# A change to a kernel

A Trainium2 kernel in raw Bass. Each change is traced through the code before it is run; then its result is given, and at the end why.

## The inputs

From the reference program:

~~~python
kernel_name = 'mk_seq_postln_d1_jaxref_r4_0f82a4'
~~~

The reference program's inputs, by name, type and shape:

~~~text
L0_attn_x: float32 [16, 512, 256]
L0_attn_w_q: float32 [256, 256]
L0_attn_w_k: float32 [256, 256]
L0_attn_w_v: float32 [256, 256]
L0_attn_w_o: float32 [256, 256]
L0_ffn_W_base: float32 [256, 256]
L0_ffn_b_base: float32 [256]
L0_ffn_W_enc: float32 [8, 256, 64]
L0_ffn_b_enc: float32 [8, 64]
L0_ffn_W_dec: float32 [8, 64, 256]
L0_ffn_b_dec: float32 [8, 256]
L0_ffn_W_down: float32 [8, 256, 64]
L0_ffn_b_down: float32 [8, 64]
L0_ffn_W_up: float32 [8, 64, 256]
L0_ffn_b_up: float32 [8, 256]
L0_ffn_connected_idx: int32 [8]
~~~

## The kernel

This version passes the check below. Parts that the changes do not touch are left out, as marked.

~~~python
from contextlib import ExitStack
import numpy as np
import concourse.bass as bass
from concourse import mybir
ACT = mybir.ActivationFunctionType
ALU = mybir.AluOpType
AX_X = mybir.AxisListType.X
F32 = mybir.dt.float32
BF16 = mybir.dt.bfloat16
I32 = mybir.dt.int32
P = 128
B, S, E = 16, 512, 256
H, HD = 16, 16
N, HE, R = 8, 64, 64
TT = S // P
EC = E // P
HC = P // HD
SLOTS = 16
GROUP = 4
KPARTS = ("hi", "hi", "mid", "hi", "lo", "mid")
QPARTS = ("hi", "mid", "hi", "lo", "hi", "mid")
PART = {"hi": 0, "mid": 1, "lo": 2}
STACK = len(KPARTS) * HD
MROWS = 2
BLOCKS = N * HE // P
GW = E + 1 + P
EPS = 1e-5
WAYS = 2
LAGS = 5
STACK_INC = 16 * 2 * len(KPARTS)
def nth(b, per, k):
    return b * per + (k + 1)
def build(nc, x, xT, wqT, wkT, wvT, woT, W_base, b_base, encT, b_enc, W_dec, decT, b_dec, b_decT,
          W_down, b_down, W_up, b_up, cidx, cosT, sinT, ident, iota, halves, out):
    with ExitStack() as ctx:
        def sb(name, shape, dt=F32):
            return ctx.enter_context(nc.sbuf_tensor(name, shape, dt))
        def psum(name, shape):
            return ctx.enter_context(nc.psum_tensor(name, shape, F32))
        def sem(name):
            return ctx.enter_context(nc.semaphore(name))
# ... lines 42 to 47 left out
        wstat = sb("wstat", [P, BLOCKS, GW])
        cos = sb("cos", [P, S])
        sin = sb("sin", [P, S])
        idn = sb("idn", [P, P])
        iot = sb("iot", [1, 2, N])
# ... lines 53 to 60 left out
        xt = sb("xt", [P, 2, EC, S])
        rope_a = sb("rope_a", [P, S])
        rope_b = sb("rope_b", [P, S])
        rope = sb("rope", [P, S])
        rem = sb("rem", [P, S])
        parts = sb("parts", [P, 2, 2, 3, S], BF16)
# ... lines 67 to 76 left out
        xres = sb("xres", [P, TT, E])
        res1 = sb("res1", [P, TT, E])
        bn1 = sb("bn1", [P, TT, 6])
        mv1 = sb("mv1", [P, TT, 2])
        ve1 = sb("ve1", [P, TT])
        rstd1 = sb("rstd1", [P, TT])
        x1 = sb("x1", [P, TT, E + 1])
        x1T = sb("x1T", [P, EC, S])
        xsum = sb("xsum", [P, EC, 2])
# ... lines 86 to 94 left out
        midT = sb("midT", [R + 1, S])
        res2 = sb("res2", [P, TT, E])
        bn2 = sb("bn2", [P, TT, 6])
        mv2 = sb("mv2", [P, TT, 2])
        ve2 = sb("ve2", [P, TT])
        rstd2 = sb("rstd2", [P, TT])
        ps_s = psum("ps_s", [P, 2, S])
        ps_m = psum("ps_m", [P, 2, S])
        ps_o = psum("ps_o", [P, S])
        ps_a = psum("ps_a", [P, S])
        ps_b = psum("ps_b", [P, S])
        ps_c = psum("ps_c", [P, S])
        const_in = sem("const_in")
        setup_pe = sem("setup_pe")
        setup_pool = sem("setup_pool")
        setup_dve = sem("setup_dve")
        sp_passed = sem("sp_passed")
        dve_passed = sem("dve_passed")
        xt_in = sem("xt_in")
        xres_in = sem("xres_in")
        stack_in = [sem("stack_in0"), sem("stack_in1")]
        mrow_in = [sem("mrow_in0"), sem("mrow_in1")]
        adapter_in = sem("adapter_in")
        out_st = [sem("out_st0"), sem("out_st1")]
        qk_mm = sem("qk_mm")
        v_mm = sem("v_mm")
        s_mm = sem("s_mm")
        m_mm = sem("m_mm")
        mt_mm = sem("mt_mm")
        pv_mm = sem("pv_mm")
        ot_mm = sem("ot_mm")
        yt_mm = sem("yt_mm")
        wo_mm = sem("wo_mm")
        x1t_mm = sem("x1t_mm")
        enc_mm = sem("enc_mm")
        stat_mm = sem("stat_mm")
        loss_mm = sem("loss_mm")
        down_mm = sem("down_mm")
        fin_mm = sem("fin_mm")
        rope_rd = sem("rope_rd")
        rope_st = sem("rope_st")
        mx_rd = sem("mx_rd")
        mt_st = sem("mt_st")
        y_st = sem("y_st")
        ln1_st = sem("ln1_st")
        x1_st = sem("x1_st")
        stat_rd = sem("stat_rd")
        pick_st = sem("pick_st")
        mid_st = sem("mid_st")
        ln2_st = sem("ln2_st")
        out_rd = sem("out_rd")
        v_st = sem("v_st")
        exp_st = sem("exp_st")
        o_st = sem("o_st")
        yt_st = sem("yt_st")
        x1t_st = sem("x1t_st")
        h_st = sem("h_st")
        hi_st = sem("hi_st")
        mid_part_st = sem("mid_part_st")
        rem_st = sem("rem_st")
        split = sem("split")
        rstd1_st = sem("rstd1_st")
        rstd2_st = sem("rstd2_st")
        wdec_tmp = hh[:, :, 0:E]
        bdec_tmp = hh[:, :, E:2 * E]
        decT_tmp = x1T
        brow_tmp = y[0:1, :, :].rearrange("p t e -> p (t e)")
        bdec_row = oT[0:1, :, :].rearrange("p g s -> p (g s)").rearrange("p (n e) -> p n e", n=N)
        BW = N * HE + E
        bpart_tmp = yT[0:1, :, :].rearrange("p c s -> p (c s)")
        def exists(b):
            return not isinstance(b, int) or 0 <= b < B
        def tok(t):
            return slice(P * t, P * (t + 1))
        def run(eng, step):
            first, last = LAGS, B - 1
            for it in range(first):
                step(it, it % WAYS)
            with eng.Fori(first, last - WAYS + 1, WAYS) as it:
                nc.disable_value_cache = True
                for w in range(WAYS):
                    eng.get_value_cache().barrier()
                    step(it + w if w else it, (first + w) % WAYS)
            nc.disable_value_cache = False
            for it in range(last, B + LAGS - 1):
                step(it, it % WAYS)
        block = ctx.enter_context(nc.Block())
        @block.sync
        def _(sp):
            n = [0]
            def wait(sem, value):
                sp.wait_ge(sem, value)
                if not isinstance(value, int):
                    sp.sem_inc(sp_passed, 1)
            def const(dst, src):
                sp.dma_start(dst, src).then_inc(const_in, 16)
                n[0] += 1
            def by_chunk(w):
                return w.rearrange("(c p) n -> p c n", p=P)
            const(wq[:, :, :], by_chunk(wqT))
            const(wk[:, :, :], by_chunk(wkT))
            const(cos[:, :], cosT)
            const(sin[:, :], sinT)
            const(wv[:, :, :], by_chunk(wvT))
            const(idn[:, :], ident)
# ... lines 200 to 215 left out
            def stack_chunk(b, par, c):
                wait(split, nth(b, 4, 2 * c + 1))
                if exists(b - 2):
                    wait(s_mm, nth(b - 2, 64, 32 * c + 31))
                for t in range(len(KPARTS)):
                    rows = slice(HD * t, HD * (t + 1))
                    heads = slice(HC * c, HC * (c + 1))
                    sp.dma_start(qs[rows, par, heads, :], parts[:, c, 0, PART[QPARTS[t]], :]
                                 ).then_inc(stack_in[c], 16)
                    sp.dma_start(ks[rows, par, heads, :], parts[:, c, 1, PART[KPARTS[t]], :]
                                 ).then_inc(stack_in[c], 16)
            def max_rows(b, par, c):
                wait(mt_st, nth(b, 4, 2 * c + 1))
                if exists(b - 2):
                    wait(s_mm, nth(b - 2, 64, 32 * c + 31))
                for k in range(MROWS):
                    sp.dma_start(qs[STACK + k:STACK + k + 1, par, HC * c:HC * (c + 1), :],
                                 mneg[:, c, k, :]).then_inc(mrow_in[c], 16)
            def store(b, j):
                wait(out_rd, nth(b, 4, 2 * j + 1))
                sp.dma_start(out[b].rearrange("(t p) e -> p t e", p=P)[:, 2 * j:2 * j + 2, :],
                             res2[:, 2 * j:2 * j + 2, :]).then_inc(out_st[j], 16)
            def load_x(b, par):
                sp.dma_start(xt[:, par, :, :], by_chunk(xT[b])).then_inc(xt_in, 16)
            def adapter(b):
# ... lines 241 to 251 left out
                sp.dma_start(wup[R:R + 1, :], b_up[bass.ds(a, 1), :]).then_inc(adapter_in, 16)
            def step(it, par):
                b0, b1, b2, b3, b4 = it, it - 1, it - 2, it - 3, it - 4
                for s in range(SLOTS):
                    if s == 0 and exists(b3):
                        if exists(b3 - 1):
                            wait(ln1_st, nth(b3 - 1, 10, 5))
                        sp.dma_start(xres[:, :, :], x[b3].rearrange("(t p) e -> p t e", p=P)
                                     ).then_inc(xres_in, 16)
                    if s == 1 and exists(b4):
                        adapter(b4)
                    if s == 3 and exists(b2):
                        max_rows(b2, par, 1)
                    if s in (6, 9) and exists(b4):
                        store(b4, (s - 6) // 3)
                    if s == 8 and exists(b0):
                        stack_chunk(b0, par, 0)
                    if s == 10 and exists(b1):
                        max_rows(b1, 1 - par, 0)
                    if s == 12 and exists(b0) and exists(b0 + 1):
                        if exists(b1):
                            wait(v_mm, nth(b1, 2, 1))
                        load_x(b0 + 1, 1 - par)
                    if s == 15 and exists(b0):
                        stack_chunk(b0, par, 1)
            load_x(0, 0)
            run(sp, step)
            for j in range(2):
                wait(out_st[j], 16 * B)
        @block.gpsimd
        def _(pool):
            nc.gpsimd.memset(vs[:, :, :, :, HD:32], 1.0).then_inc(setup_pool, 1)
            pool.wait_ge(setup_pool, 1)
            nc.gpsimd.memset(mhalf[:, :], -0.5).then_inc(setup_pool, 1)
            pool.wait_ge(setup_pool, 2)
            nc.gpsimd.memset(ks[STACK:STACK + MROWS, :, :, :], 1.0).then_inc(setup_pool, 1)
            pool.wait_ge(setup_pool, 3)
            def inv_std(b, j, var, ve, rstd, done):
                pool.wait_ge(var, nth(b, 10, 5 * j + 4))
                nc.gpsimd.tensor_tensor(rstd[:, 2 * j:2 * j + 2], ve[:, 2 * j:2 * j + 2],
                                        mhalf[:, :], ALU.pow).then_inc(done, 1)
            def remainder(b, n):
                pool.wait_ge(hi_st, nth(b, 4, n))
                if n or exists(b - 1):
                    pool.wait_ge(split, nth(b, 4, n - 1))
                nc.gpsimd.tensor_tensor(rem[:, :], rope[:, :], parts[:, n // 2, n % 2, 0, :],
                                        ALU.subtract).then_inc(rem_st, 1)
            def low_part(b, n):
                pool.wait_ge(mid_part_st, nth(b, 4, n))
                nc.gpsimd.tensor_tensor(parts[:, n // 2, n % 2, 2, :], rem[:, :],
                                        parts[:, n // 2, n % 2, 1, :],
                                        ALU.subtract).then_inc(split, 1)
            def step(it, par):
                b0, b3, b4 = it, it - 3, it - 4
                for s in range(SLOTS):
                    if s - 1 in ROTATE and exists(b0):
                        low_part(b0, ROTATE.index(s - 1))
                    if s in (6, 7) and exists(b3):
                        inv_std(b3, s - 6, ln1_st, ve1, rstd1, rstd1_st)
                    if s in (5, 7) and exists(b4):
                        inv_std(b4, (s - 5) // 2, ln2_st, ve2, rstd2, rstd2_st)
                    if s in ROTATE and exists(b0):
                        remainder(b0, ROTATE.index(s))
            run(pool, step)
        @block.scalar
        def _(act):
            def copy(dst, src, **kw):
                return nc.scalar.activation(dst, src, ACT.Copy, **kw)
            def exp(b, par, s, j):
                k = 4 * s + j
                act.wait_ge(s_mm, nth(b, 64, k))
                if s >= 2:
                    act.wait_ge(pv_mm, nth(b, 16, s - 2))
                elif exists(b - 1):
                    act.wait_ge(pv_mm, nth(b - 1, 16, 14 + s))
                nc.scalar.activation(pr[:, s % 2, j, :], ps_s[:, k % 2, :], ACT.Exp,
                                     scale=float(HD) ** -0.5).then_inc(exp_st, 1)
            def store_o(b, g):
                act.wait_ge(pv_mm, nth(b, 16, 4 * g + 3))
                if exists(b - 1):
                    act.wait_ge(ot_mm, nth(b - 1, 4, 3))
                copy(oT[:, g, :], ps_o[:, :]).then_inc(o_st, 1)
            def store_v(b, par, j):
                act.wait_ge(v_mm, nth(b, 2, j))
                if exists(b - 2):
                    act.wait_ge(pv_mm, nth(b - 2, 16, 15))
                copy(vs[:, par, 2 * j:2 * j + 2, :, 0:HD],
                     ps_a[:, :].rearrange("p (t h d) -> p t h d", t=2, h=H)).then_inc(v_st, 1)
            def store_yt(b, j):
                act.wait_ge(yt_mm, nth(b, 2, j))
                if exists(b - 1):
                    act.wait_ge(wo_mm, nth(b - 1, 2, 1))
                copy(yT[:, :, 2 * P * j:2 * P * (j + 1)],
                     ps_a[:, :].rearrange("p (c s) -> p c s", c=EC)).then_inc(yt_st, 1)
            def store_x1t(b, j):
                act.wait_ge(x1t_mm, nth(b, 2, j))
                if exists(b - 1):
                    act.wait_ge(fin_mm, nth(b - 1, 2, 1))
                for c in range(EC):
                    copy(x1T[:, c, 2 * P * j:2 * P * (j + 1)], ps_c[:, 2 * P * c:2 * P * (c + 1)],
                         accum_out=xsum[:, c, j:j + 1]).then_inc(x1t_st, 1)
            def store_h(b, t, bank):
                act.wait_ge(enc_mm, nth(b, 4, t))
                if exists(b - 1):
                    act.wait_ge(stat_mm, nth(b - 1, 4, 3))
                nc.scalar.activation(hh[:, t, :], bank[:, :], ACT.Relu).then_inc(h_st, 1)
            def high_part(b, n):
                act.wait_ge(rope_st, nth(b, 4, n))
                if exists(b - 1):
                    act.wait_ge(stack_in[n // 2], STACK_INC * b)
                copy(parts[:, n // 2, n % 2, 0, :], rope[:, :]).then_inc(hi_st, 1)
            def middle_part(b, n):
                act.wait_ge(rem_st, nth(b, 4, n))
                copy(parts[:, n // 2, n % 2, 1, :], rem[:, :]).then_inc(mid_part_st, 1)
            def step(it, par):
                b0, b1, b2, b3 = it, it - 1, it - 2, it - 3
                for s in range(SLOTS):
                    if exists(b2):
                        exp(b2, par, s, 0)
                    if exists(b3):
                        if s in (8, 9):
                            store_x1t(b3, s - 8)
                        if s in (9, 10, 11, 12):
                            store_h(b3, s - 9, ps_c if s == 11 else ps_b)
                    if exists(b2):
                        for j in range(1, GROUP):
                            exp(b2, par, s, j)
                    if s == 0 and exists(b3):
                        store_o(b3, 3)
                    if s in (4, 8, 12) and exists(b2):
                        store_o(b2, s // 4 - 1)
                    if s in (4, 5) and exists(b3):
                        store_yt(b3, s - 4)
                    if s in (10, 11) and exists(b1):
                        store_v(b1, 1 - par, s - 10)
                    if s - 1 in ROTATE and exists(b0):
                        middle_part(b0, ROTATE.index(s - 1))
                    if s in ROTATE and exists(b0):
                        high_part(b0, ROTATE.index(s))
            act.wait_ge(setup_dve, SETUP_DVE)
            act.wait_ge(setup_pool, 3)
            run(act, step)
        @block.vector
        def _(dve):
            n = [0]
            def setup(ins):
                ins.then_inc(setup_dve, 1)
                n[0] += 1
            def seen():
                dve.wait_ge(setup_dve, n[0])
            setup(nc.vector.memset(bias3[:, :], 0.0))
            setup(nc.vector.memset(ones3[:, :], 1.0))
            setup(nc.vector.memset(one1[:, :], 1.0))
            setup(nc.vector.memset(x1[:, :, E:E + 1], 1.0))
            setup(nc.vector.memset(midT[R:R + 1, :], 1.0))
            setup(nc.vector.memset(wstat[:, :, E:GW], 0.0))
            dve.wait_ge(const_in, 16 * CONSTS)
            seen()
            for lo_, hi_ in ((0, S), (S, BW)):
                w = hi_ - lo_
                src = brow_tmp[:, lo_:hi_]
                b16 = bpart_tmp[:, 0:S // 2].bitcast(BF16)[:, 0:w]
                setup(nc.vector.tensor_copy(b16, src))
                setup(nc.vector.tensor_copy(bias3[0:1, lo_:hi_], src))
                seen()
                setup(nc.vector.tensor_tensor(rope[0:1, 0:w], src, b16, ALU.subtract))
                seen()
                setup(nc.vector.tensor_copy(b16, rope[0:1, 0:w]))
                setup(nc.vector.tensor_copy(bias3[32:33, lo_:hi_], rope[0:1, 0:w]))
                seen()
                setup(nc.vector.tensor_tensor(bias3[64:65, lo_:hi_], rope[0:1, 0:w], b16,
                                              ALU.subtract))
                seen()
            setup(nc.vector.tensor_scalar(wstat[:, :, 0:E], wdec_tmp, -2.0, None, ALU.mult))
            for m in range(BLOCKS):
                setup(nc.vector.tensor_tensor_reduce(junk[:, 0:E], wdec_tmp[:, m, :],
                                                     bdec_tmp[:, m, :], 2.0, 0.0, ALU.mult,
                                                     ALU.add, wstat[:, m, E:E + 1]))
                seen()
            for a in range(N):
                setup(nc.vector.tensor_tensor_reduce(junk[0:1, 0:E], bdec_row[:, a, :],
                                                     bdec_row[:, a, :], float(S), 0.0, ALU.mult,
                                                     ALU.add, bnorm[0:1, a:a + 1]))
                seen()
            setup(nc.vector.tensor_scalar(bdecT[:, :, :], bdecT[:, :, :], -2.0, None, ALU.mult))
            setup(nc.vector.tensor_copy(cidf[:, :], cand[0:1, 3, :].bitcast(I32)))
            dve.wait_ge(setup_pe, 1)
            for k in range(2):
                rows = slice(HE * k, HE * (k + 1))
                setup(nc.vector.tensor_copy(
                    wstat[rows, :, E + 1 + HE * k:E + 1 + HE * (k + 1)],
                    ps_b[rows, :].rearrange("p (m c) -> p m c", m=BLOCKS)[:, :, HE * k:HE * (k + 1)]))
            seen()
            assert n[0] == SETUP_DVE, n[0]
            def maximum(b, par, s, t):
                k = 4 * s + t
                dve.wait_ge(m_mm, nth(b, 64, k))
                if k == 0 and exists(b - 2):
                    dve.wait_ge(mt_mm, nth(b - 2, 2, 1))
                nc.vector.tensor_reduce(mx[:, par, t, s:s + 1], ps_m[:, k % 2, :], AX_X,
                                        ALU.max).then_inc(mx_rd, 1)
            def rotate(b, n):
                dve.wait_ge(qk_mm, nth(b, 4, n))
                if n or exists(b - 1):
                    dve.wait_ge(rope_st, nth(b, 4, n - 1))
                nc.vector.tensor_tensor(rope_a[:, :], ps_a[:, :], cos[:, :], ALU.mult)
                nc.vector.tensor_tensor(rope_b[0:64, :], ps_a[64:P, :], sin[0:64, :], ALU.mult)
                nc.vector.tensor_tensor(rope_b[64:P, :], ps_a[0:64, :], sin[64:P, :],
                                        ALU.mult).then_inc(rope_rd, 1)
                dve.wait_ge(rope_rd, nth(b, 4, n))
                if n or exists(b - 1):
                    dve.wait_ge(rem_st, nth(b, 4, n - 1))
                nc.vector.tensor_tensor(rope[:, :], rope_a[:, :], rope_b[:, :],
                                        ALU.add).then_inc(rope_st, 1)
            def negate(b, c):
                dve.wait_ge(mt_mm, nth(b, 2, c))
                if exists(b - 1):
                    dve.wait_ge(mrow_in[c], 16 * MROWS * b)
                nc.vector.tensor_scalar(mneg[:, c, 0, :], ps_a[0:HC, :], -1.0, None,
                                        ALU.mult).then_inc(mt_st, 1)
                dve.wait_ge(mt_st, nth(b, 4, 2 * c))
                nc.vector.scalar_tensor_tensor(out=mneg[:, c, 1, :], in0=ps_a[0:HC, :], scalar=-1.0,
                                               in1=mneg[:, c, 0, :], op0=ALU.mult,
                                               op1=ALU.subtract).then_inc(mt_st, 1)
            def divide(b, t):
                dve.wait_ge(ot_mm, nth(b, 4, t))
                if t or exists(b - 1):
                    dve.wait_ge(y_st, nth(b, 8, 2 * t - 1))
                v = ps_b[:, :].rearrange("p (h d) -> p h d", h=H)
# ... lines 481 to 484 left out
                nc.vector.tensor_tensor(y[:, t, :].rearrange("p (h d) -> p h d", h=H),
                                        v[:, :, 0:HD],
                                        rsum[:, :].unsqueeze(2).to_broadcast([P, H, HD]),
                                        ALU.mult).then_inc(y_st, 1)
            def variance(b, j, ready, done, bank, other, res, bn, mv, ve, used):
                dve.wait_ge(ready, nth(b, 2, j))
                if exists(b - 1):
                    dve.wait_ge(used, nth(b - 1, 4, 2 * j + 1))
                tiles = slice(2 * j, 2 * j + 2)
                nc.vector.tensor_tensor(res[:, tiles, :], bank[:, :].rearrange("p (t e) -> p t e", t=2),
                                        other[:, tiles, 0:E], ALU.add).then_inc(done, 1)
                dve.wait_ge(done, nth(b, 10, 5 * j))
                nc.vector.bn_stats(bn[:, 2 * j, :], res[:, 2 * j, :])
                nc.vector.bn_stats(bn[:, 2 * j + 1, :], res[:, 2 * j + 1, :]).then_inc(done, 1)
                dve.wait_ge(done, nth(b, 10, 5 * j + 1))
                if not isinstance(b, int):
                    dve.sem_inc(dve_passed, 1)
                nc.vector.bn_aggr(mv[:, 2 * j, :], bn[:, 2 * j, :]).then_inc(done, 1)
                nc.vector.bn_aggr(mv[:, 2 * j + 1, :], bn[:, 2 * j + 1, :]).then_inc(done, 1)
                dve.wait_ge(done, nth(b, 10, 5 * j + 3))
                nc.vector.tensor_scalar(ve[:, tiles], mv[:, tiles, 1], EPS, None,
                                        ALU.add).then_inc(done, 1)
            def normalise(b, j, rready, res, mv, rstd, dst, done):
                dve.wait_ge(rready, nth(b, 2, j))
                for t in (2 * j, 2 * j + 1):
                    nc.vector.tensor_scalar(dst[:, t, 0:E], res[:, t, :], mv[:, t, 0:1],
                                            rstd[:, t:t + 1], ALU.subtract,
                                            ALU.mult).then_inc(done, 1)
            def weigh(b, m):
                dve.wait_ge(stat_mm, nth(b, 4, m))
                if m == 0 and exists(b - 1):
                    dve.wait_ge(loss_mm, nth(b - 1, 1, 0))
                if m or exists(b - 1):
                    dve.wait_ge(stat_rd, nth(b, 4, m - 1))
                bank = ps_b if m % 2 else ps_c
                nc.vector.tensor_tensor_reduce(junk[:, :], bank[:, 0:GW], wstat[:, m, :], 1.0, 0.0,
                                               ALU.mult, ALU.add,
                                               acc[:, m:m + 1]).then_inc(stat_rd, 1)
            def pick(b):
                k = [0]
                def link(ins):
                    ins.then_inc(pick_st, 1)
                    k[0] += 1
                    if k[0] < 7:
                        dve.wait_ge(pick_st, nth(b, 7, k[0] - 1))
# ... lines 530 to 534 left out
                link(nc.vector.tensor_scalar(cand[:, 0, :], loss, lm[:, 0:1], -1000.0, ALU.is_le,
                                             ALU.mult))
                link(nc.vector.tensor_tensor(cand[:, 1, :], cand[:, 0, :], iot[:, 1, :], ALU.add))
                link(nc.vector.tensor_reduce(lm[:, 1:2], cand[:, 1, :], AX_X, ALU.min))
                link(nc.vector.tensor_scalar(cand[:, 2, :], iot[:, 0, :], lm[:, 1:2], None,
                                             ALU.is_equal))
                link(nc.vector.tensor_tensor_reduce(cand[:, 0, :], cand[:, 2, :], cidf[:, :], 1.0,
                                                    0.0, ALU.mult, ALU.add, lm[:, 2:3]))
                link(nc.vector.tensor_copy(idx[:, :], lm[:, 2:3]))
            def middle(b):
                dve.wait_ge(down_mm, nth(b, 1, 0))
                if exists(b - 1):
                    dve.wait_ge(fin_mm, nth(b - 1, 2, 1))
                nc.vector.tensor_scalar(midT[0:R, :], ps_c[0:R, :], bdn[:, 0:1], 0.0, ALU.add,
                                        ALU.max).then_inc(mid_st, 1)
            def step(it, par):
                b0, b1, b2, b3, b4 = it, it - 1, it - 2, it - 3, it - 4
                for s in range(SLOTS):
                    if exists(b1):
                        maximum(b1, 1 - par, s, 0)
                    if exists(b4):
                        if s == 0:
                            weigh(b4, 3)
                        if s == 1:
                            pick(b4)
                        if s == 4:
                            dve.wait_ge(adapter_in, 64 * (b4 + 1))
                            middle(b4)
                    if s in (2, 3, 4, 5) and exists(b3):
                        divide(b3, s - 2)
                    if s in (6, 7) and exists(b3):
                        dve.wait_ge(xres_in, 16 * (b3 + 1))
                        variance(b3, s - 6, wo_mm, ln1_st, ps_b, xres, res1, bn1, mv1, ve1, x1_st)
                    if s in (5, 7) and exists(b4):
                        j = (s - 5) // 2
                        if exists(b4 - 1):
                            dve.wait_ge(out_st[j], 16 * b4)
                        variance(b4, j, fin_mm, ln2_st, ps_c, x1, res2, bn2, mv2, ve2, out_rd)
                    if s in (13, 14, 15) and exists(b3):
                        weigh(b3, s - 13)
                    if exists(b1):
                        maximum(b1, 1 - par, s, 1)
                    if s == 2 and exists(b2):
                        negate(b2, 1)
                    if s in ROTATE and exists(b0):
                        rotate(b0, ROTATE.index(s))
                    if s == 9 and exists(b1):
                        negate(b1, 0)
                    if exists(b1):
                        maximum(b1, 1 - par, s, 2)
                        maximum(b1, 1 - par, s, 3)
                    if s in (6, 7) and exists(b3):
                        j = s - 6
                        if exists(b3 - 1):
                            dve.wait_ge(stat_mm, nth(b3 - 1, 4, 3))
                            dve.wait_ge(ln2_st, nth(b3 - 1, 10, 5 * j))
                        normalise(b3, j, rstd1_st, res1, mv1, rstd1, x1, x1_st)
                    if s in (5, 8) and exists(b4):
                        normalise(b4, (s - 5) // 3, rstd2_st, res2, mv2, rstd2, res2, out_rd)
            run(dve, step)
        @block.tensor
        def _(pe):
            def mm(dst, lhsT, rhs, first=True, last=True):
                return nc.tensor.matmul(dst, lhsT, rhs, start=first, stop=last,
                                        skip_group_check=True)
            pe.wait_ge(const_in, 16 * CONSTS)
            for m in range(BLOCKS):
                for c in range(EC):
                    ins = mm(ps_b[:, tok(m)], decT_tmp[:, c, tok(m)], decT_tmp[:, c, tok(m)],
                             c == 0, c == EC - 1)
            ins.then_inc(setup_pe, 1)
            pe.wait_ge(setup_dve, SETUP_DVE)
            pe.wait_ge(setup_pool, 3)
            def scores(b, par, s, j):
                g, c = s // TT, s % TT
                h = GROUP * g + j
                if j == 0 and c == 0 and g % 2 == 0:
                    pe.wait_ge(mrow_in[g // 2], 16 * MROWS * (b + 1))
                k = 4 * s + j
                if k >= 2:
                    pe.wait_ge(exp_st, nth(b, 64, k - 2))
                elif exists(b - 1):
                    pe.wait_ge(exp_st, nth(b - 1, 64, 62 + k))
                rows = slice(0, STACK + MROWS)
                mm(ps_s[:, k % 2, :], ks[rows, par, h, tok(c)], qs[rows, par, h, :]).then_inc(s_mm, 1)
            def max_scores(b, par, s, t):
                if t == 0 and s % HC == 0:
                    pe.wait_ge(stack_in[s // HC], STACK_INC * (b + 1))
                k = 4 * s + t
                if k >= 2:
                    pe.wait_ge(mx_rd, nth(b, 64, k - 2))
                elif exists(b - 1):
                    pe.wait_ge(mx_rd, nth(b - 1, 64, 62 + k))
                rows = slice(0, STACK)
                mm(ps_m[:, k % 2, :], qs[rows, par, s, tok(t)], ks[rows, par, s, :]).then_inc(m_mm, 1)
# ... lines 630 to 643 left out
            def project(b, par, n):
# ... lines 645 to 647 left out
                if n == 0:
                    if exists(b - 1):
                        pe.wait_ge(rope_rd, nth(b - 1, 4, 3))
                elif n == 2 and exists(b - 3):
                    pe.wait_ge(yt_st, nth(b - 3, 2, 1))
# ... lines 653 to 656 left out
                else:
                    pe.wait_ge(rope_rd, nth(b, 4, n - 1))
                w = wk if n % 2 else wq
                for e in range(EC):
                    ins = mm(ps_a[:, :], w[:, e, tok(c)], xt[:, par, e, :], e == 0, e == EC - 1)
                ins.then_inc(qk_mm, 1)
            def project_v(b, par, j):
                if j:
                    pe.wait_ge(v_st, nth(b, 2, 0))
                else:
                    pe.wait_ge(mt_st, nth(b, 4, 1))
                for t in range(2):
                    for e in range(EC):
                        ins = mm(ps_a[:, E * t:E * (t + 1)], xt[:, par, e, tok(2 * j + t)],
                                 wv[:, e, :], e == 0, e == EC - 1)
                ins.then_inc(v_mm, 1)
            def turn_maxima(b, par, c):
                pe.wait_ge(mx_rd, nth(b, 64, 32 * c + 31))
                if c and exists(b + 2):
                    pe.wait_ge(rope_rd, nth(b + 2, 4, 1))
                elif c and exists(b + 1):
                    pe.wait_ge(rope_rd, nth(b + 1, 4, 3))
                elif c:
                    pe.wait_ge(v_st, nth(b, 2, 1))
                elif exists(b + 1):
                    pe.wait_ge(rope_rd, nth(b + 1, 4, 2))
                else:
                    pe.wait_ge(yt_st, nth(b - 2, 2, 1))
# ... lines 685 to 688 left out
            def turn_o(b, t):
                if t:
                    pe.wait_ge(y_st, nth(b, 8, 2 * t - 1))
                else:
                    pe.wait_ge(o_st, nth(b, 4, 3))
                    if exists(b - 1):
                        pe.wait_ge(stat_rd, nth(b - 1, 4, 3))
                for g in range(H // GROUP):
                    ins = nc.tensor.transpose(ps_b[:, tok(g)], oT[:, g, tok(t)], idn[:, :])
                ins.then_inc(ot_mm, 1)
# ... lines 699 to 711 left out
            def output(b, j):
                pe.wait_ge(yt_st, nth(b, 2, j))
                if j:
                    pe.wait_ge(ln1_st, nth(b, 10, 0))
                else:
                    pe.wait_ge(y_st, nth(b, 8, 7))
                for t in range(2):
                    for c in range(EC):
                        ins = mm(ps_b[:, E * t:E * (t + 1)], yT[:, c, tok(2 * j + t)], wo[:, c, :],
                                 c == 0, c == EC - 1)
                ins.then_inc(wo_mm, 1)
            def turn_x1(b, j):
                pe.wait_ge(x1_st, nth(b, 4, 2 * j + 1))
                if j:
                    pe.wait_ge(x1t_st, nth(b, 4, 1))
                elif exists(b - 1):
                    pe.wait_ge(ln2_st, nth(b - 1, 10, 5))
                for c in range(EC):
                    for t in range(2):
                        ins = nc.tensor.transpose(ps_c[:, tok(2 * c + t)], x1[:, 2 * j + t, tok(c)],
                                                  idn[:, :])
                ins.then_inc(x1t_mm, 1)
            def encode(b, t, bank):
                pe.wait_ge(x1t_st, nth(b, 4, 2 * (t // 2) + 1))
                if t == 0:
                    pe.wait_ge(ln1_st, nth(b, 10, 5))
                elif t == 1:
                    pe.wait_ge(h_st, nth(b, 4, 0))
# ... lines 740 to 747 left out
            def statistics(b, m):
                bank = ps_b if m % 2 else ps_c
                if m == 0:
                    pe.wait_ge(h_st, nth(b, 4, 3))
                elif m >= 2:
                    pe.wait_ge(stat_rd, nth(b, 4, m - 2))
                for t in range(TT):
                    mm(bank[:, 0:E + 1], hh[:, t, tok(m)], x1[:, t, :], t == 0, t == TT - 1)
            def statistics_h(b, m):
                bank = ps_b if m % 2 else ps_c
                for t in range(TT):
                    ins = mm(bank[:, E + 1:GW], hh[:, t, tok(m)], hh[:, t, tok(m)], t == 0,
                             t == TT - 1)
                ins.then_inc(stat_mm, 1)
            def losses(b):
                pe.wait_ge(stat_rd, nth(b, 4, 3))
                for c in range(EC):
                    for j in range(2):
                        mm(ps_c[0:1, 0:N], xsum[:, c, j:j + 1], bdecT[:, c, :], c == 0 and j == 0,
                           False)
                mm(ps_c[0:1, 0:N], one1[:, :], bnorm[:, :], False, False)
                for m in range(BLOCKS):
                    ins = mm(ps_c[0:1, 2 * m:2 * m + 2], acc[:, m:m + 1], half[:, :], False,
                             m == BLOCKS - 1)
                ins.then_inc(loss_mm, 1)
            def down(b):
                pe.wait_ge(adapter_in, 64 * (b + 1))
                pe.wait_ge(pick_st, nth(b, 7, 1))
                for c in range(EC):
                    ins = mm(ps_c[0:R, :], wdn[:, c, :], x1T[:, c, :], c == 0, c == EC - 1)
                ins.then_inc(down_mm, 1)
            def finish(b, j, t):
                if t == 0:
                    if j:
                        pe.wait_ge(ln2_st, nth(b, 10, 0))
                    else:
                        pe.wait_ge(mid_st, nth(b, 1, 0))
# ... lines 785 to 789 left out
                if t:
                    ins.then_inc(fin_mm, 1)
            def step(it, par):
                b0, b1, b2, b3, b4 = it, it - 1, it - 2, it - 3, it - 4
                for s in range(SLOTS):
                    def pair(k):
                        if exists(b2):
                            scores(b2, par, s, k)
                        if exists(b1):
                            max_scores(b1, 1 - par, s, k)
                    pair(0)
                    if s in ROTATE and exists(b0):
                        project(b0, par, ROTATE.index(s))
                    if s == 2 and exists(b2):
                        turn_maxima(b2, par, 1)
                    if s == 4 and exists(b3):
                        turn_y(b3, 0)
                    if s == 9 and exists(b1):
                        turn_maxima(b1, 1 - par, 0)
                    if s in (10, 11) and exists(b1):
                        project_v(b1, 1 - par, s - 10)
                    pair(1)
                    if s == 0 and exists(b3):
                        values(b3, 1 - par, SLOTS - 1)
                    elif s and exists(b2):
                        values(b2, par, s - 1)
                    pair(2)
                    if exists(b4):
                        if s == 0:
                            losses(b4)
                        if s == 3:
                            down(b4)
                        if s == 4:
                            finish(b4, 0, 0)
                    if exists(b3):
                        if s in (1, 2, 3, 4):
                            turn_o(b3, s - 1)
                        if s == 5:
                            turn_y(b3, 1)
                        if s == 6:
                            output(b3, 1)
                        if s in (7, 8):
                            turn_x1(b3, s - 7)
                        if s in (9, 10, 11):
                            encode(b3, s - 8, ps_c if s == 10 else ps_b)
                        if s >= 12:
                            statistics(b3, s - 12)
                    pair(3)
                    if exists(b4):
                        if s == 4:
                            finish(b4, 0, 1)
                        if s == 6:
                            finish(b4, 1, 0)
                            finish(b4, 1, 1)
                    if exists(b3):
                        if s == 5:
                            output(b3, 0)
                        if s == 8:
                            encode(b3, 0, ps_b)
                        if s >= 12:
                            statistics_h(b3, s - 12)
            run(pe, step)
CONSTS = 14 + N + 4
SETUP_DVE = 6 + 2 * 6 + 1 + BLOCKS + N + 2 + 2
ROTATE = (0, 1, 8, 13)
def _layouts(inp):
    def c(a):
        return np.ascontiguousarray(a)
    x = np.asarray(inp["L0_attn_x"])
    d = {"x": c(x), "xT": c(x.transpose(0, 2, 1))}
    for k in "qk":
        w = np.asarray(inp[f"L0_attn_w_{k}"]).reshape(EC, HC, HD // 2, 2, E)
        d[f"w{k}T"] = c(w.transpose(4, 0, 3, 2, 1).reshape(E, E))
    d["wvT"] = c(np.asarray(inp["L0_attn_w_v"]).T)
    d["woT"] = c(np.asarray(inp["L0_attn_w_o"]).T)
    d["W_base"] = c(inp["L0_ffn_W_base"])
    d["b_base"] = c(np.asarray(inp["L0_ffn_b_base"]).reshape(1, E))
    d["encT"] = c(np.asarray(inp["L0_ffn_W_enc"]).transpose(1, 0, 2).reshape(E, N * HE))
    d["b_enc"] = c(np.asarray(inp["L0_ffn_b_enc"]).reshape(1, N * HE))
    W_dec = np.asarray(inp["L0_ffn_W_dec"]).reshape(N * HE, E)
    d["W_dec"], d["decT"] = c(W_dec), c(W_dec.T)
    d["b_dec"] = c(inp["L0_ffn_b_dec"])
    d["b_decT"] = c(np.asarray(inp["L0_ffn_b_dec"]).T)
    for k in ("W_down", "b_down", "W_up", "b_up"):
        d[k] = c(inp[f"L0_ffn_{k}"])
    d["cidx"] = c(np.asarray(inp["L0_ffn_connected_idx"]).reshape(1, N))
    f = np.float32
    angles = np.power(f(10000.0), f(2.0) * np.arange(HD // 2, dtype=f) / f(HD))
    theta = (angles[:, None] * np.arange(S, dtype=f)[None, :]).astype(np.float64)
    turn = np.repeat(np.cos(theta).astype(f), HC, axis=0)
    d["cosT"] = c(np.concatenate([turn, turn]))
    turn = np.repeat(np.sin(theta).astype(f), HC, axis=0)
    d["sinT"] = c(np.concatenate([-turn, turn]))
    d["ident"] = np.eye(P, dtype=f)
    d["iota"] = c(np.arange(N, dtype=f)[None, None] + np.array([0, 1000], f)[None, :, None])
    d["halves"] = c((np.arange(P)[:, None] // HE == np.arange(2)[None]).astype(f))
    return d
def kernel(**inputs):
    import concourse.bacc as bacc
    from concourse.bass_utils import run_bass_kernel_spmd
    nc = bacc.Bacc("TRN2", target_bir_lowering=False, num_devices=1)
    arrays = _layouts(inputs)
    args = {k: nc.dram_tensor(k, a.shape, mybir.dt.from_np(a.dtype), kind="ExternalInput").ap()
            for k, a in arrays.items()}
    out = nc.dram_tensor("out", (B, S, E), F32, kind="ExternalOutput").ap()
    build(nc, **args, out=out)
    r = run_bass_kernel_spmd(nc, [arrays], core_ids=[0])
    return r.results[0]["out"]
~~~

## The check

Each version is built for the chip and then run in the instruction-level simulator with its race detector on. The run must end, and the outputs must be finite and agree with the reference within bounds. A version can fail by a data race, a semaphore race, a deadlock, NaN or inf, wrong values, a read of memory that it has not written, or a refusal by the build. The simulator fills memory that was never written with NaN and refuses most reads of bytes that still belong to an earlier tile.

## Change 1, to the kernel above

~~~diff
--- before.py
+++ after.py
@@ -110,6 +110,7 @@
         setup_dve = sem("setup_dve")
         sp_passed = sem("sp_passed")
         dve_passed = sem("dve_passed")
+        pool_passed = sem("pool_passed")
         xt_in = sem("xt_in")
         xres_in = sem("xres_in")
         stack_in = [sem("stack_in0"), sem("stack_in1")]
@@ -131,30 +132,31 @@
         loss_mm = sem("loss_mm")
         down_mm = sem("down_mm")
         fin_mm = sem("fin_mm")
-        rope_rd = sem("rope_rd")
-        rope_st = sem("rope_st")
         mx_rd = sem("mx_rd")
         mt_st = sem("mt_st")
         y_st = sem("y_st")
         ln1_st = sem("ln1_st")
-        x1_st = sem("x1_st")
         stat_rd = sem("stat_rd")
         pick_st = sem("pick_st")
         mid_st = sem("mid_st")
         ln2_st = sem("ln2_st")
-        out_rd = sem("out_rd")
         v_st = sem("v_st")
         exp_st = sem("exp_st")
         o_st = sem("o_st")
         yt_st = sem("yt_st")
         x1t_st = sem("x1t_st")
         h_st = sem("h_st")
+        rope_rd = sem("rope_rd")
         hi_st = sem("hi_st")
         mid_part_st = sem("mid_part_st")
+        rope_mul = sem("rope_mul")
+        rope_st = sem("rope_st")
         rem_st = sem("rem_st")
         split = sem("split")
         rstd1_st = sem("rstd1_st")
         rstd2_st = sem("rstd2_st")
+        x1_st = sem("x1_st")
+        out_rd = sem("out_rd")
         wdec_tmp = hh[:, :, 0:E]
         bdec_tmp = hh[:, :, E:2 * E]
         decT_tmp = x1T
@@ -290,6 +292,24 @@
                 pool.wait_ge(var, nth(b, 10, 5 * j + 4))
                 nc.gpsimd.tensor_tensor(rstd[:, 2 * j:2 * j + 2], ve[:, 2 * j:2 * j + 2],
                                         mhalf[:, :], ALU.pow).then_inc(done, 1)
+            def normalise(b, j, rready, res, mv, rstd, dst, done):
+                pool.wait_ge(rready, nth(b, 2, j))
+                if not isinstance(b, int):
+                    pool.sem_inc(pool_passed, 1)
+                for t in (2 * j, 2 * j + 1):
+                    nc.gpsimd.tensor_scalar(dst[:, t, 0:E], res[:, t, :], mv[:, t, 0:1],
+                                            rstd[:, t:t + 1], ALU.subtract,
+                                            ALU.mult).then_inc(done, 1)
+            def rotate(b, n):
+                pool.wait_ge(rope_rd, nth(b, 4, n))
+                if n or exists(b - 1):
+                    pool.wait_ge(rem_st, nth(b, 4, n - 1))
+                for k, (src, turn) in enumerate(((rope_a, cos), (rope_b, sin))):
+                    nc.gpsimd.tensor_tensor(src[:, :], src[:, :], turn[:, :],
+                                            ALU.mult).then_inc(rope_mul, 1)
+                    pool.wait_ge(rope_mul, nth(b, 8, 2 * n + k))
+                nc.gpsimd.tensor_tensor(rope[:, :], rope_a[:, :], rope_b[:, :],
+                                        ALU.add).then_inc(rope_st, 1)
             def remainder(b, n):
                 pool.wait_ge(hi_st, nth(b, 4, n))
                 if n or exists(b - 1):
@@ -304,14 +324,23 @@
             def step(it, par):
                 b0, b3, b4 = it, it - 3, it - 4
                 for s in range(SLOTS):
+                    if s - 2 in ROTATE and exists(b0):
+                        low_part(b0, ROTATE.index(s - 2))
                     if s - 1 in ROTATE and exists(b0):
-                        low_part(b0, ROTATE.index(s - 1))
+                        remainder(b0, ROTATE.index(s - 1))
+                    if s in ROTATE and exists(b0):
+                        rotate(b0, ROTATE.index(s))
                     if s in (6, 7) and exists(b3):
-                        inv_std(b3, s - 6, ln1_st, ve1, rstd1, rstd1_st)
+                        j = s - 6
+                        inv_std(b3, j, ln1_st, ve1, rstd1, rstd1_st)
+                        if exists(b3 - 1):
+                            pool.wait_ge(stat_mm, nth(b3 - 1, 4, 3))
+                            pool.wait_ge(ln2_st, nth(b3 - 1, 10, 5 * j))
+                        normalise(b3, j, rstd1_st, res1, mv1, rstd1, x1, x1_st)
                     if s in (5, 7) and exists(b4):
-                        inv_std(b4, (s - 5) // 2, ln2_st, ve2, rstd2, rstd2_st)
-                    if s in ROTATE and exists(b0):
-                        remainder(b0, ROTATE.index(s))
+                        j = (s - 5) // 2
+                        inv_std(b4, j, ln2_st, ve2, rstd2, rstd2_st)
+                        normalise(b4, j, rstd2_st, res2, mv2, rstd2, res2, out_rd)
             run(pool, step)
         @block.scalar
         def _(act):
@@ -355,6 +384,13 @@
                 if exists(b - 1):
                     act.wait_ge(stat_mm, nth(b - 1, 4, 3))
                 nc.scalar.activation(hh[:, t, :], bank[:, :], ACT.Relu).then_inc(h_st, 1)
+            def store_qk(b, n):
+                act.wait_ge(qk_mm, nth(b, 4, n))
+                if n or exists(b - 1):
+                    act.wait_ge(rope_st, nth(b, 4, n - 1))
+                copy(rope_a[:, :], ps_a[:, :])
+                copy(rope_b[0:64, :], ps_a[64:P, :])
+                copy(rope_b[64:P, :], ps_a[0:64, :]).then_inc(rope_rd, 1)
             def high_part(b, n):
                 act.wait_ge(rope_st, nth(b, 4, n))
                 if exists(b - 1):
@@ -384,10 +420,12 @@
                         store_yt(b3, s - 4)
                     if s in (10, 11) and exists(b1):
                         store_v(b1, 1 - par, s - 10)
+                    if s in ROTATE and exists(b0):
+                        store_qk(b0, ROTATE.index(s))
                     if s - 1 in ROTATE and exists(b0):
-                        middle_part(b0, ROTATE.index(s - 1))
-                    if s in ROTATE and exists(b0):
-                        high_part(b0, ROTATE.index(s))
+                        high_part(b0, ROTATE.index(s - 1))
+                    if s - 2 in ROTATE and exists(b0):
+                        middle_part(b0, ROTATE.index(s - 2))
             act.wait_ge(setup_dve, SETUP_DVE)
             act.wait_ge(setup_pool, 3)
             run(act, step)
@@ -450,19 +488,6 @@
                     dve.wait_ge(mt_mm, nth(b - 2, 2, 1))
                 nc.vector.tensor_reduce(mx[:, par, t, s:s + 1], ps_m[:, k % 2, :], AX_X,
                                         ALU.max).then_inc(mx_rd, 1)
-            def rotate(b, n):
-                dve.wait_ge(qk_mm, nth(b, 4, n))
-                if n or exists(b - 1):
-                    dve.wait_ge(rope_st, nth(b, 4, n - 1))
-                nc.vector.tensor_tensor(rope_a[:, :], ps_a[:, :], cos[:, :], ALU.mult)
-                nc.vector.tensor_tensor(rope_b[0:64, :], ps_a[64:P, :], sin[0:64, :], ALU.mult)
-                nc.vector.tensor_tensor(rope_b[64:P, :], ps_a[0:64, :], sin[64:P, :],
-                                        ALU.mult).then_inc(rope_rd, 1)
-                dve.wait_ge(rope_rd, nth(b, 4, n))
-                if n or exists(b - 1):
-                    dve.wait_ge(rem_st, nth(b, 4, n - 1))
-                nc.vector.tensor_tensor(rope[:, :], rope_a[:, :], rope_b[:, :],
-                                        ALU.add).then_inc(rope_st, 1)
             def negate(b, c):
                 dve.wait_ge(mt_mm, nth(b, 2, c))
                 if exists(b - 1):
@@ -504,12 +529,6 @@
                 dve.wait_ge(done, nth(b, 10, 5 * j + 3))
                 nc.vector.tensor_scalar(ve[:, tiles], mv[:, tiles, 1], EPS, None,
                                         ALU.add).then_inc(done, 1)
-            def normalise(b, j, rready, res, mv, rstd, dst, done):
-                dve.wait_ge(rready, nth(b, 2, j))
-                for t in (2 * j, 2 * j + 1):
-                    nc.vector.tensor_scalar(dst[:, t, 0:E], res[:, t, :], mv[:, t, 0:1],
-                                            rstd[:, t:t + 1], ALU.subtract,
-                                            ALU.mult).then_inc(done, 1)
             def weigh(b, m):
                 dve.wait_ge(stat_mm, nth(b, 4, m))
                 if m == 0 and exists(b - 1):
@@ -548,7 +567,7 @@
                 nc.vector.tensor_scalar(midT[0:R, :], ps_c[0:R, :], bdn[:, 0:1], 0.0, ALU.add,
                                         ALU.max).then_inc(mid_st, 1)
             def step(it, par):
-                b0, b1, b2, b3, b4 = it, it - 1, it - 2, it - 3, it - 4
+                b1, b2, b3, b4 = it - 1, it - 2, it - 3, it - 4
                 for s in range(SLOTS):
                     if exists(b1):
                         maximum(b1, 1 - par, s, 0)
@@ -576,21 +595,11 @@
                         maximum(b1, 1 - par, s, 1)
                     if s == 2 and exists(b2):
                         negate(b2, 1)
-                    if s in ROTATE and exists(b0):
-                        rotate(b0, ROTATE.index(s))
                     if s == 9 and exists(b1):
                         negate(b1, 0)
                     if exists(b1):
                         maximum(b1, 1 - par, s, 2)
                         maximum(b1, 1 - par, s, 3)
-                    if s in (6, 7) and exists(b3):
-                        j = s - 6
-                        if exists(b3 - 1):
-                            dve.wait_ge(stat_mm, nth(b3 - 1, 4, 3))
-                            dve.wait_ge(ln2_st, nth(b3 - 1, 10, 5 * j))
-                        normalise(b3, j, rstd1_st, res1, mv1, rstd1, x1, x1_st)
-                    if s in (5, 8) and exists(b4):
-                        normalise(b4, (s - 5) // 3, rstd2_st, res2, mv2, rstd2, res2, out_rd)
             run(dve, step)
         @block.tensor
         def _(pe):
~~~

### Trace

1. Hunks in order.
- New semaphore `pool_passed`. `rope_rd`, `rope_st`, `x1_st`, `out_rd` are only declared later; `rope_mul` is new.
- Pool gains `normalise` (x1/res2, mv, rstd) and `rotate` (rope_a, rope_b, cos, sin, rope).
- Pool `step`: `low_part` at s-2, `remainder` at s-1, `rotate` at s, then normalise after each `inv_std`.
- ACT gains `store_qk`, which copies ps_a to rope_a and rope_b. `high_part` moves to s-1 and `middle_part` to s-2.
- DVE loses `rotate` and `normalise`, with their waits on qk_mm, rope_st, rope_rd, rem_st, rstd*_st, stat_mm and ln2_st. DVE `step` drops b0.

2. Names and operands. The remaining DVE `step` lines use b1 to b4 only, so the removed b0 is not needed. Pool's new operands are rope_a, rope_b, cos, sin, rope, res1, res2, x1, mv and rstd, all from `sb(...)`. None is PSUM, which GpSimd cannot touch. ACT may read PSUM, and its fp32 copies write SBUF. The half copies move partitions 64:128 to 0:64 and back, 64 lanes starting at 0 or 64, as the old DVE multiplies did. SBUF does not grow.

3. Does rope_rd still protect ps_a? `store_qk` issues three copies, and only the third has `.then_inc(rope_rd, 1)`. The Trainium skill, on the PSUM page, describes the ScalarE queue as strict FIFO, and engine-attached updates fire on completion. The third copy's increment therefore stands behind the first two. PE's `project` n=1 waits rope_rd 4b+1, and n=0 waits 4(b-1)+4. `turn_maxima` c=1 waits rope_rd(b+2, 1). The count remains one per n, so b=0 ends at 4 and b=15 at 64. Parts of `project` and `turn_maxima` are left out; their printed rope_rd waits keep the same meaning.

4. rope_a and rope_b. Writer for n is ACT, after `act.wait_ge(rope_st, nth(b, 4, n - 1))`, and rope_st is on the final add, the last reader. At b=0, n=0 there is no wait and no earlier user. Pool waits `rope_rd`, multiplies rope_a in place, waits rope_mul 8b+2n+1, multiplies rope_b, waits 8b+2n+2, then adds. For b=0: 1,2 / 3,4 / 5,6 / 7,8. For b=1 it starts at 9. Two increments times four n equals 8, matching the stride. Both products are complete before the add.

5. Who fills cos and sin before Pool reads them, and what of DVE's setup use of rope? Pool itself never waits for const_in. The path is DVE `wait_ge(const_in, 16 * CONSTS)`, then setup_dve increments, then ACT `wait_ge(setup_dve, SETUP_DVE)`, then store_qk, then rope_rd, then Pool. That chain orders both the loads and the setup accesses to rope[0:1].

6. rope, rem and parts. `rotate(n)` overwrites rope after rem_st(n-1). That remainder waited hi_st(n-1), so ACT's read and Pool's own read are over. `remainder(n)` overwrites rem after split(n-1), and split(n-1) follows both readers of rem, since low_part waits mid_part_st. The high part is rewritten only after `stack_in[n // 2]` reaches 192b. middle_part(n) is issued one slot later than high_part(n), and low_part waits for it, so mid and lo inherit that wait.

7. Does the new slot order deadlock? Trace n=0,1:
- ACT s0: store_qk(0); it needs PE's project(0) in s0 and rope_st(b-1,3).
- Pool s0: rotate(0), needs rem_st(b-1,3), from Pool s14 earlier, fed by ACT s14.
- ACT s1: store_qk(1) needs rope_st(0), then high_part(0). Pool s1: remainder(0) then rotate(1).
- ACT s2: high_part(1), needing rotate(1), then middle_part(0), needing remainder(0). Pool s2: low_part(0), then remainder(1), needing hi_st(1), which ACT issued before middle_part(0).
- ACT s3: middle_part(1). Pool s3: low_part(1).
SP's chunk 0 at s8 then sees split 4b+2. For n=2 the slots are 8, 9, 10; for n=3 they are 13, 14, 15. Pool s15 makes split 4b+4, and SP chunk 1 at s15 takes it. 13+2=15 fits in SLOTS, so nothing spills past b=15.

8. PE against ACT. project(1) at PE s1 needs ACT s0 finished: its exps need only PE pairs 0 to 3 of s0, and store_o(b3,3) needs values(b3,15), before pair(2) of s0. turn_maxima(b1,0) at PE s9 needs store_qk(2), ACT s8: its exps need pairs of PE s8. PE s8 holds turn_x1(b3,1), which needs x1t_st 4b+2 from store_x1t, placed in ACT right after exp j=0. No cycle arises. turn_maxima at PE s2 needs store_qk(1), hence Pool rotate(0), which does not depend on PE s2.

9. Pool's normalise and the rest of the pipeline. Pool s5: inv_std(b4,0) needs ln2_st 10b+5, from DVE s5. Pool s6: inv_std(b3,0) needs DVE s6; the waits stat_mm(b4,3) and ln2_st(b4,0) come from the previous step and DVE s5. Pool s7: ln1_st(b3,9) from DVE s7, then ln2_st(b4,5), also DVE s7, whose variance(b4,1) needs fin_mm from PE s6. PE s7 waits x1_st(b3,1), from Pool s6, and ln2_st(b4,5). In DVE s7 both variances precede maximum t=1, so PE's stall before pair(3) does not block them. PE s8 gets x1_st 4b+4 from Pool s7. SP stores at s6 and s9 get out_rd from Pool s5 and s7. These also run without a cycle.

10. Data ordering that DVE program order used to give. DVE variance(b4) reads x1, now written by Pool. Is there a wait? It waits fin_mm(b4); PE issued finish after turn_x1(b4,1), which waited x1_st 4b+4 and thus saw all four tiles. Ordered. Hidden lines of `finish` are not needed for this.
Rewriting res1, mv1, bn1 and ve1 at b+1 waits x1_st(b,2j+1). For res2 and mv2 it is out_rd, plus out_st for the outgoing DMA.
Pool's x1 overwrite keeps the two moved waits: stat_mm for PE reads, ln2_st for DVE's add. rstd is read after `pool.wait_ge(rready, nth(b, 2, j))`. The next inv_std follows a new variance that waited on the old normalise.

11. Semaphore ownership. rope_rd is incremented by ACT only; rope_st, rope_mul, x1_st and out_rd by Pool only. Each has one source in queue order, with waits at exact multiples. pool_passed is never waited on. In the loop, Fori covers it=5..14 in pairs, with static steps 0..4 and 15..19 around it; the parity passed is (5+w)%2, consistent.

12. Arithmetic. The same fp32 products, sum, subtract and multiply are used; Copy adds nothing. Values should match the earlier ones.

13. Weighing. No fault follows from a printed line. Remaining doubts are the builder's acceptance of GpSimd `tensor_scalar` with two [P,1] scalars and register use on Pool in the loop, about which the Trainium skill does not say anything decisive. The riskiest new access is DVE's read of Pool-written x1 in variance(b4), closed by `pe.wait_ge(x1_st, nth(b, 4, 2 * j + 1))` ahead of fin_mm. The forecast is a pass.

Verdict before the run: it passes the check (chance of passing: 85 in 100).

### Result

The version passed the check.

## Why change 1 passed

A near version failed with a data race:

~~~text
RaceCondition: Serialization hazard (Pool instruction with Q7 core 0 reading SBUF partitions 64-79 then Pool instruction with Q7 core 4 reading SBUF partitions 64-79): the earlier instruction is Pool instruction #9 and engine Pool is only synchronized with Pool instructions through #7 when the current instruction issues; two Q7 cores both reading, or both writing, the same 16 SBUF partitions at the same time can corrupt data and hang the Pool engine (seen on trn2 hardware). Make the Pool engine wait for the earlier instruction's completion before it issues the current one.
Earlier instruction:
[cut]
~~~

From that version to this one (the hunks that bear on the fault; 3 others are left out):

~~~diff
--- before.py
+++ after.py
@@ -301,14 +304,10 @@
                 pool.wait_ge(rope_rd, nth(b, 4, n))
                 if n or exists(b - 1):
-                    pool.wait_ge(rope_st, nth(b, 4, n - 1))
                     pool.wait_ge(rem_st, nth(b, 4, n - 1))
-                nc.gpsimd.tensor_tensor(rope_b[0:64, :], rope_a[64:P, :], sin[64:P, :],
-                                        ALU.mult).then_inc(rope_mul, 1)
-                nc.gpsimd.tensor_tensor(rope_b[64:P, :], rope_a[0:64, :], sin[0:64, :],
-                                        ALU.mult).then_inc(rope_mul, 1)
-                nc.gpsimd.tensor_tensor(rope[:, :], rope_a[:, :], cos[:, :],
-                                        ALU.mult).then_inc(rope_mul, 1)
-                pool.wait_ge(rope_mul, nth(b, 12, 3 * n + 2))
-                nc.gpsimd.tensor_tensor(rope[:, :], rope[:, :], rope_b[:, :],
+                for k, (src, turn) in enumerate(((rope_a, cos), (rope_b, sin))):
+                    nc.gpsimd.tensor_tensor(src[:, :], src[:, :], turn[:, :],
+                                            ALU.mult).then_inc(rope_mul, 1)
+                    pool.wait_ge(rope_mul, nth(b, 8, 2 * n + k))
+                nc.gpsimd.tensor_tensor(rope[:, :], rope_a[:, :], rope_b[:, :],
                                         ALU.add).then_inc(rope_st, 1)
             def remainder(b, n):
@@ -389,6 +388,8 @@
                 act.wait_ge(qk_mm, nth(b, 4, n))
                 if n or exists(b - 1):
-                    act.wait_ge(rope_mul, nth(b, 12, 3 * n - 1))
-                copy(rope_a[:, :], ps_a[:, :]).then_inc(rope_rd, 1)
+                    act.wait_ge(rope_st, nth(b, 4, n - 1))
+                copy(rope_a[:, :], ps_a[:, :])
+                copy(rope_b[0:64, :], ps_a[64:P, :])
+                copy(rope_b[64:P, :], ps_a[0:64, :]).then_inc(rope_rd, 1)
             def high_part(b, n):
                 act.wait_ge(rope_st, nth(b, 4, n))
@@ -888,5 +889,5 @@
     d["cosT"] = c(np.concatenate([turn, turn]))
     turn = np.repeat(np.sin(theta).astype(f), HC, axis=0)
-    d["sinT"] = c(np.concatenate([turn, -turn]))
+    d["sinT"] = c(np.concatenate([-turn, turn]))
     d["ident"] = np.eye(P, dtype=f)
     d["iota"] = c(np.arange(N, dtype=f)[None, None] + np.array([0, 1000], f)[None, :, None])
~~~

The change moves the rotary multiply from Vector to Pool, and the half swap is where it could most easily break. The near version swapped on Pool. Its first multiply read `rope_a[64:P, :]` and `sin[64:P, :]`; with cores counted from the operand's start partition, core 0 reads 64-79. Its third multiply read `rope_a[:, :]` and `cos[:, :]` from start 0, where core 4 reads 64-79. No wait stood between them. The message describes such a pair. Its printed part names no source lines, but among the printed Pool lines only the first multiply reads from start 64, so #9 is that multiply and the current instruction is the third.

The passing version swaps on ACT: `copy(rope_b[0:64, :], ps_a[64:P, :])` and `copy(rope_b[64:P, :], ps_a[0:64, :])`. Pool then multiplies `src[:, :]` by `turn[:, :]`, all from start 0, so each core keeps its own 16 partitions. The sign order of `sinT` matches this, as `rope_b` is already swapped when `sin` is applied. The other printed Pool operands in the steps also start at 0. The setup memset of `ks[STACK:STACK + MROWS, :, :, :]` starts at 96, but `pool.wait_ge(setup_pool, 2)` before it and `pool.wait_ge(setup_pool, 3)` after it fence it.

The deciding rule, two cores both reading the same 16 partitions, comes from the message.

The trace in hindsight. The forecast was right. Steps 4, 6, 7 and 10 carried it: rope_mul's stride of 8, the rem and parts reuse, the slot order, and the x1 waits agree with the code when recounted. The gap is in step 2: it lists Pool's operands and rules out PSUM, but never asks which core serves which partitions, the hazard that the near version met. It notes the half copies only as ACT operands. Steps 3 and 8 lean partly on `project` and `turn_maxima`, whose bodies are partly left out, though the waits used are printed. The pass settles step 13's doubts on building the Pool `tensor_scalar` with two [P,1] scalars and on Pool registers in the loop; a run on the chip is not run.

To carry over. When elementwise work moves to Pool, list the start partition of every operand of neighbouring Pool instructions; where two starts differ and nothing waits between them, check whether different cores read or write the same 16 partitions, or do the partition shift on another engine.
